# A change to a kernel

A Trainium2 kernel in raw Bass for eight cores. Each change is traced through the code before it is run; then its result is given, and at the end why.

## The inputs

The reference program's inputs, by name, type and shape, before any split over the cores:

~~~text
L0_attn_x: float32 [8, 1024, 256]
L0_attn_Wq_down: float32 [256, 1024]
L0_attn_Wk_down: float32 [256, 1024]
L0_attn_Wv_down: float32 [256, 1024]
L0_attn_Wq_up_c: float32 [64, 8]
L0_attn_Wq_up_e: float32 [64, 8]
L0_attn_Wk_up_c: float32 [64, 8]
L0_attn_Wk_up_e: float32 [64, 8]
L0_attn_Wv_up: float32 [64, 16]
L0_attn_Wc: float32 [256, 256]
L0_ffn_Win: float32 [256, 64]
L0_ffn_bin_: float32 [64]
L0_ffn_W1: float32 [64, 16]
L0_ffn_b1: float32 [64, 16]
L0_ffn_W2: float32 [64, 16]
L0_ffn_b2: float32 [64]
L0_ffn_Wout: float32 [64, 256]
L0_ffn_bout: float32 [256]
L0_c: float32 [8, 256]
L0_wmod: float32 [256, 1536]
L1_attn_W_in: float32 [1024, 256]
L1_attn_conv_w: float32 [512, 4]
L1_attn_conv_b: float32 [512]
L1_attn_A_log: float32 [16]
L1_attn_D: float32 [512]
L1_attn_W_x: float32 [96, 512]
L1_attn_W_dt: float32 [512, 64]
L1_attn_b_dt: float32 [512]
L1_attn_W_out: float32 [256, 512]
L1_ffn_W_exp: float32 [256, 1024]
L1_ffn_b_exp: float32 [1024]
L1_ffn_up_weights: float32 [10, 512, 2, 2]
L1_ffn_up_bias: float32 [1024]
L1_ffn_down_weights: float32 [10, 512, 2, 2]
L1_ffn_W_con: float32 [1024, 256]
L1_ffn_b_con: float32 [256]
L1_ffn_down_bias: float32 [256]
L1_c: float32 [8, 256]
L1_wmod: float32 [256, 1536]
~~~

## The kernel

This version passes the check below. Parts that the changes do not touch are left out, as marked.

~~~python
from contextlib import ExitStack
import concourse.bass as bass
from concourse import mybir
P = 128
ALU = mybir.AluOpType
ACT = mybir.ActivationFunctionType
F32 = mybir.dt.float32
BF16 = mybir.dt.bfloat16
I32 = mybir.dt.int32
AX_X = mybir.AxisListType.X
MASKED = -1e30
LN_EPS = 1e-5
HALF = 512
DONE = 10 ** 6
class Count:
    def __init__(self, sem, per, unit=1):
        self.sem, self.per, self.unit, self.made = sem, per, unit, 0
    def step(self, ins):
        self.made += 1
        ins.then_inc(self.sem, self.unit)
    def at(self, n):
        return n * self.unit
class After:
    def __init__(self, count, before):
        self.sem, self.step, self.count, self.before = count.sem, count.step, count, before
    def at(self, n):
        return self.count.at(self.before + n)
def adaln_kernel(nc, t):
    T, C = t["out"].shape
    H, L, DH, DE = 16, 64, 16, 8
    NT, CT, NH = T // P, C // P, T // HALF
    SCALE = float(DH) ** -0.5
    M, J = 64, 16
# ... lines 34 to 37 left out
    F = t["L1_ffn_W_expT"].shape[0]
    FT = F // P
    LOW, HIGH = P.bit_length() - 1, FT.bit_length() - 1
    LOW_W = sum(FT * 2 ** (lv + 1) for lv in range(LOW))
    PIECES = 3
    PIECE_OF = ((0, 0, 0, 1, 1, 2), (0, 1, 2, 0, 1, 0))
    KROWS = len(PIECE_OF[0]) * DH
    NEAR = KROWS + PIECES
    HG = 4
    UNITS = [(g, half) for g in range(H // HG - 2) for half in range(NH)]
    UNITS += [(g, half) for half in range(NH) for g in range(H // HG - 2, H // HG)]
    BLOCKS = [(g * HG + h, q, k) for g, half in UNITS for q in range(half * NT // NH, (half + 1) * NT // NH)
              for k in range(q + 1) for h in range(HG)]
    PER_CHUNK = 8
    CHUNKS = len(BLOCKS) // PER_CHUNK
    SPARTS = [(h, HALF // (z - a), q, a, z) for g in range(H // HG) for q in range(NT)
              for a, z in [(a, min(a + HALF, (q + 1) * P)) for a in range(0, (q + 1) * P, HALF)]
              for h in range(g * HG, (g + 1) * HG, HALF // (z - a))]
    half_ends = [n // PER_CHUNK for n, (h, q, k) in enumerate(BLOCKS) if k == q and q % 4 == 3 and h % HG == HG - 1]
    unit_starts = [0] + [end + 1 for end in half_ends[:-1]]
    MAXES, LAG = len(SPARTS) * HG // H, 2
# ... lines 59 to 66 stand in the diff
    TURN_BANKS, SUM_BANKS = (0, 1), (2, 3)
    ADDED, SUMMED, POOLED, BEHIND = (0, 2, 4, 6), (1, 5), (3, 7), DTL + 1
    Z_BANKS, Z_PLACE, Z_STEP = ((2, 3), (0, 1)), 90, 4
    XR = R + 2 * S
    TH, QU = NT // NH, HALF // 2
# ... lines 72 to 79 left out
    def max_bank(n):
        return MAX_BANKS[n % len(MAX_BANKS)] if n < MAXES else MAX_BANKS[n % 2]
    with ExitStack() as ctx:
# ... lines 83 to 85 left out
        def ev(name):
            if name not in sems:
                sems[name] = ctx.enter_context(nc.semaphore(name))
            return sems[name]
# ... lines 90 to 93 left out
        PS = ctx.enter_context(nc.psum_tensor("PS", [P, 8, 512], F32))
        ident = sb("ident", [P, P])
# ... lines 96 to 100 left out
        w_qk = sb("w_qk", [P, CT, 2, 3, H * DE])
# ... lines 102 to 120 left out
        gelu_b = sb("gelu_b", [P, FT])
        w_con = sb("w_con", [P, FT, C])
        bias_out1 = sb("bias_out1", [P, C])
        low_w = sb("low_w", [P, LOW_W])
        high_w = sb("high_w", [P, 2, HIGH, 2, 2, FT // 2])
        bexp = sb("bexp", [P, FT])
        bexp_t = sb("bexp_t", [P, 3, FT // 2])
        up_bias = sb("up_bias", [P, FT])
        cT = sb("cT", [P, 2, CT])
        mod_b = sb("mod_b", [P, 2, 4, CT])
        X = sb("X", [P, NT, C])
# ... lines 132 to 136 left out
        slots = sb("slots", [P, H * NT, 2])
        negm = sb("negm", [P, HG * NT])
        n_rest = sb("n_rest", [HG * NT, P])
        n_pieces = sb("n_pieces", [HG * NT, PIECES, P], BF16)
# ... lines 141 to 144 left out
        z_places = [low_w[:, n * DI:(n + 1) * DI] for n in range(3)]
# ... lines 146 to 149 left out
        path = cos[:, :].rearrange("p (f i) -> p f i", f=FT)
# ... lines 151 to 156 left out
        arena = sb("arena", [P, ARENA])
        def part(at, cols, dt=F32, rows=P):
            words = cols if dt == F32 else cols // 2
            assert at + words <= ARENA, (at, words)
# ... lines 161 to 168 stand in the diff
        def flat(tile):
            return tile[:, :, :].rearrange("p a n -> p (a n)")
        wmod = ((flat(X)[:, 0:6 * C], flat(w_con)[:, 0:6 * C]), (flat(w_exp)[:, 0:6 * C], low_w[:, 0:6 * C]))
        c_bc = path_half[:, :].rearrange("p (l k c) -> p l k c", l=2, k=CT)
# ... lines 173 to 177 left out
        high_t = [w_exp[:, 0, :], w_exp[:, 1, :], low_w[:, 0:FT * P]]
        xn = part(10240, NT * C).rearrange("p (i c) -> p i c", i=NT)
        normal = {1: x_in, 2: x_in, 3: xn}
        q_st = part(0, H * T, BF16).rearrange("p (h t) -> p h t", h=H)
        k_st = part(8192, H * T, BF16).rearrange("p (h t) -> p h t", h=H)
        V_COLS = NT * H * (DH + 1)
        v_flat = part(16384, V_COLS + 16)
        v_aug = v_flat[:, 0:V_COLS].rearrange("p (i h d) -> p i h d", i=NT, h=H)
        P_AT, P_RING = 16384 + V_COLS + 16, 4
        rope_e, rope_r, qk_rest = [], [], []
        for at in (8192, P_AT):
            rope_e.append(part(at, T))
            rope_r.append(part(at + T, T))
            qk_rest.append(part(at + 2 * T, 2 * T).rearrange("p (e t) -> p e t", e=2))
# ... lines 192 to 194 left out
        piece_at += [part(P_AT + 4 * T + T // 2 * i, T, BF16) for i in range(2 * PIECES)]
        pieces = [[piece_at[2 * (m * PIECES + n):2 * (m * PIECES + n) + 2] for n in range(PIECES)] for m in range(2)]
        pT = [part(P_AT + i * PER_CHUNK * P, PER_CHUNK * P) for i in range(P_RING)]
        y_at = part(P_AT + P_RING * PER_CHUNK * P, NT * C).rearrange("p (i c) -> p i c", i=NT)
        oT = [part(P_AT + P_RING * PER_CHUNK * P + NT * C + HALF * i, HALF) for i in range(1)]
        o_rec = recip[:, :, :].rearrange("p a i -> p (a i)").rearrange("p (i h) -> p i h", h=HG)
        yT = part(0, CT * T).rearrange("p (k t) -> p k t", k=CT)
        h_r = [part(T * i, T) for i in range(HRING - 1)] + [cos[:, :]]
        bb = [part(T * (HRING - 1 + i), T) for i in range(2)]
        xs = part(0, DTL * T).rearrange("p (d t) -> p d t", d=DTL)
        at = T * (HRING + 1)
        dt_t = part(at, DTL * T).rearrange("p (d t) -> p d t", d=DTL)
        dtx = part(at + DTL * T, DTL * T).rearrange("p (d t) -> p d t", d=DTL)
        y_s = part(at + 2 * DTL * T, NT * DI).rearrange("p (i d) -> p i d", i=NT)
        at += 3 * DTL * T
        u_r = [part(at + i * T, T) for i in range(URING)]
        a_psum = [PS[:, b:b + 2, :].rearrange("p a n -> p (a n)") for b in ABANKS]
        x_rows = dtx[0:XR, 3]
        front = [[part(first + i * QU, QU) for i in range(7)] for first in (2 * T, at - NT * DI // 2)]
        s0, g0, g0_v = ([f[n] for f in front] for n in range(3))
        r0 = [f[3:] for f in front]
        r0_v = [[part(8 * T + i * QU, QU) for i in range(2)], [path_half[:, i * QU:(i + 1) * QU] for i in range(2)]]
        yg = [part((2 + i) * DI, DI) for i in range(2)]
        ygT = [part((4 + i) * DI, DI).rearrange("p (d t) -> p d t", d=DTL) for i in range(2)]
        gl = part(0, FT * T).rearrange("p (f t) -> p f t", f=FT)
# ... lines 220 to 228 left out
        ones_d = dram("ones_d", (P, 384), BF16)
# ... lines 230 to 247 left out
        q_stacks_in = count("q_stacks_in", 2 * len(PIECE_OF[0]), 16)
        k_stacks_in = count("k_stacks_in", 2 * len(PIECE_OF[0]) + 1, 16)
        smax_psum = count("smax_psum", len(SPARTS))
        smax_read = count("smax_read", len(SPARTS))
        negm_ready = count("negm_ready", H // HG)
        negm_T = count("negm_T", H // HG)
        negm_split = count("negm_split", H // HG)
        negm_in = count("negm_in", PIECES * H // HG, 16)
# ... lines 256 to 258 left out
        oT_ready = count("oT_ready", NH * H // HG)
        o_psum = count("o_psum", NH * H // HG)
        o_read = count("o_read", NH * H // HG)
        gated = count("gated", 3)
        w_con_ready = count("w_con_ready", FT // 2)
# ... lines 264 to 284 left out
        def by_norm(name, per):
            c = count(name, len(NORMS) * per)
            return {n: [After(c, NORMS.index((n, h)) * per) for h in range(NH)] for n in (1, 2, 3)}
# ... lines 288 to 305 left out
        f_psum = count("f_psum", FT * NH)
        f_ready = count("f_ready", FT * NH)
# ... lines 308 to 312 left out
        def begins(eng, name):
            names = list(last_of)
            for c, n in last_of[names[names.index(name) - 1]]:
                eng.wait_ge(c.sem, c.at(n))
# ... lines 317 to 324 left out
        def advance(parts, until):
            while True:
                first = min(parts, key=lambda part: part[0])
# ... lines 328 to 335 left out
        def at_step(st):
            return RATE * (st - FRONT_STEP)
        def own_step(engine, eng, ins):
            o = own[engine]
            o.step(ins)
            eng.wait_ge(o.sem, o.at(o.made))
        block = ctx.enter_context(nc.Block())
        @block.sync
        def _(sp):
            sp.dma_start(cT[:, :, :].rearrange("p l k -> p (l k)"), t["cT"]).then_inc(ev("c_loaded"), 16)
            for k in range(CT):
                sp.dma_start(wmod[0][k][:, 0:2 * C], t["L0_wmod"][k * P:(k + 1) * P, 0:2 * C]).then_inc(
                    ev("mod_a_loads"), 16)
            for h in range(NH):
                x_loaded[h].step(sp.dma_start(x_in[:, half_tiles(h), :], tokens(t["x"], h)))
            for m, n in enumerate("qkv"):
                sp.dma_start(wT[m], t[f"W{n}T"].rearrange("(k p) c -> p k c", p=P)).then_inc(
                    ev(f"{n}_loads"), 16)
            sp.dma_start(cos[:, :], t["cos"]).then_inc(ev("rope_loads"), 16)
            sp.dma_start(sin[:, :], t["sin"]).then_inc(ev("rope_loads"), 16)
            for k in range(CT):
                sp.dma_start(wmod[0][k][:, 2 * C:], t["L0_wmod"][k * P:(k + 1) * P, 2 * C:]).then_inc(ev("mod_loads"), 16)
                sp.dma_start(wmod[1][k], t["L1_wmod"][k * P:(k + 1) * P, :]).then_inc(ev("mod_loads"), 16)
            sp.wait_ge(ev("ones_row_set"), 1)
            sp.dma_start(ones_d, ones_row).then_inc(ev("ones_out"), 16)
            def load(name, dst, src):
                sp.dma_start(dst, src).then_inc(ev(name), 16)
            def by_rows(name):
                return t[name].rearrange("(k p) n -> p k n", p=P)
            load("attn_loads", w_c[:, :, :], by_rows("L0_attn_Wc"))
# ... lines 366 to 372 stand in the diff
            def stack_piece(m, n, e):
                stack = (q_st, k_st)[m]
                for i in range(ROWS):
                    if PIECE_OF[m][i] == n:
                        rows = slice(ROWS * e + i, KROWS, 2 * ROWS)
                        (q_stacks_in, k_stacks_in)[m].step(sp.dma_start(stack[rows], pieces[m][n][e]))
            for e in range(2):
# ... lines 380 to 396 stand in the diff
            load("high_loads", up_bias[:, :], t["up_bias"])
            sp.wait_ge(ev("gates_ready"), 1)
            load("down_loads", w_con[:, :, :], by_rows("L1_ffn_W_con"))
            load("down_loads", bias_out1[:, :], t["L1_ffn_b_con"].partition_broadcast(P))
            load("down_loads", dn_bias, t["L1_ffn_down_bias"].partition_broadcast(P))
            load("ssm_loads", a_neg[:, :], t["L1_attn_A_log"].partition_broadcast(P))
            load("ssm_loads", w_in1[:, :, :], by_rows("L1_attn_W_inT"))
            load("ssm_loads", conv_w[:, :, :], by_rows("L1_attn_conv_w"))
            load("ssm_loads", conv_b[:, :], t["conv_b"])
            load("ssm_loads", b_dt[:, :], t["b_dt"])
            load("ssm_loads", d_all[:, :], t["L1_attn_D"].partition_broadcast(P))
            load("ssm_loads", w_x[:, :, 0:R + 2 * S], by_rows("L1_attn_W_xT"))
            load("ssm_loads", w_dt[:, :], t["L1_attn_W_dtT"])
            load("ssm_loads", w_out1[:, :, :], by_rows("L1_attn_W_outT"))
            sp.wait_ge(ev("up_paths"), 1)
            load("down_loads", low_w[:, :], t["down_low"])
            for hg in range(H // HG):
                wait(negm_split, hg + 1)
                for n in range(PIECES):
                    row = KROWS + n
                    negm_in.step(sp.dma_start(
                        q_st[row:row + 1, hg * HG:(hg + 1) * HG].rearrange("n h t -> n (h t)"),
                        n_pieces[:, n, :]))
            for h in range(NH):
                wait(x_rows_ready[h], 1)
                b_out[h].step(sp.dma_start(b_d[:, half_cols(h)], x_rows[R:R + S, half_cols(h)]))
            for h in range(NH):
                wait(b_out[h], 1)
            for s in range(S):
# ... lines 426 to 430 left out
                bb_in[s % 2].step(sp.dma_start(bb[(s + 1) % 2], b_d[s].partition_broadcast(P)))
        @block.gpsimd
        def _(pool):
            pool.memset(ones_row, 1.0).then_inc(ev("ones_row_set"), 1)
            pool.memset(ident[:, :], 0.0).then_inc(ev("made"), 1)
            pool.memset(mask_qk[:, :], 0.0).then_inc(ev("made"), 1)
            pool.memset(mask_kq[:, :], 0.0).then_inc(ev("made"), 1)
            pool.memset(slots[:, :, :], MASKED).then_inc(ev("made"), 1)
            pool.wait_ge(ev("made"), 4)
            pool.affine_select(out=ident[:, :], in_=ident[:, :], compare_op=ALU.not_equal, fill=1.0, base=0,
                               pattern=[[-1, P]], channel_multiplier=1).then_inc(ev("made"), 1)
            pool.affine_select(out=mask_qk[:, :], in_=mask_qk[:, :], compare_op=ALU.is_ge, fill=MASKED, base=0,
                               pattern=[[-1, P]], channel_multiplier=1).then_inc(ev("made"), 1)
            pool.affine_select(out=mask_kq[:, :], in_=mask_kq[:, :], compare_op=ALU.is_ge, fill=MASKED, base=0,
                               pattern=[[1, P]], channel_multiplier=-1).then_inc(ev("made"), 1)
            pool.wait_ge(ev("made"), 7)
            pool.tensor_copy(identb[:, :], ident[:, :]).then_inc(ev("made"), 1)
            def paths(done, low_first):
                size, at = FT * 2, 0
                entry = low_w[:, 0:size]
                for n in range(1, LOW):
                    new = FT * 2 ** (n + 1)
                    at += FT * 2 ** n
                    w = low_w[:, at:at + new]
                    to = (path[:, :, :].rearrange("p f i -> p (f i)") if n % 2 == 0 else path_half[:, :])[:, 0:new]
                    if low_first:
                        r = 2 ** n
                        o, i, v = (z.rearrange("p (f h r) -> p f h r", f=FT, h=2) for z in (to, w, to))
                        for h in range(2):
                            ins = pool.tensor_tensor(o[:, :, h], i[:, :, h],
                                                     entry.rearrange("p (f r) -> p f r", f=FT), ALU.mult)
# ... lines 462 to 469 left out
            def high_level(x, side, m, scratch, done):
# ... lines 471 to 474 left out
                pieces = [(a, slice(a * step, (a + 1) * step)) for a in range(FT // 2 // step)]
                if step == 1:
                    pieces = [(None, slice(0, FT // 2))]
# ... lines 478 to 483 left out
                t0, t1, t2 = (z[:, 0:FT // 2 * n].rearrange("p (a c) -> p a c", a=FT // 2) for z in scratch)
# ... lines 485 to 498 left out
                steps_done[done] = steps_done.get(done, 0) + 1
                pool.wait_ge(ev(done), steps_done[done])
            steps_done = {}
            pool.wait_ge(ev("gates_ready"), 1)
# ... lines 503 to 509 stand in the diff
            gated.step(pool.tensor_tensor(w_out0[:, :], w_out0[:, :], gates[:, 1, :], ALU.mult))
            pool.wait_ge(ev("high_loads"), 64)
            pool.wait_ge(ev("down_loads"), 64)
            pool.wait_ge(ev("up_copied"), FT // 2 + 1)
# ... lines 514 to 527 left out
            def steps(h):
                yield place(h, 20)
                pool.wait_ge(ln_hT[1][h].sem, ln_hT[1][h].at(CT))
                rows = X[:, half_tiles(h), :]
                x_biased[h].step(pool.tensor_tensor(rows, rows, bias_out0[:, :].unsqueeze(1).broadcast_to([P, TH, C]),
                                                    ALU.add))
            advance(due([steps(h) for h in range(NH)]), DONE - 1)
            def add_scaled(m):
                s, i = m // DTL, 2 * (m % DTL) + 1
                if i in POOLED:
                    j = POOLED.index(i)
                    pool.wait_ge(y_scaled.sem, y_scaled.at(m + 1))
                    if s:
                        done = (s - 1) * len(POOLED) + j + 1
                        pool.wait_ge(y_pooled.sem, y_pooled.at(done))
                    else:
                        pool.wait_ge(d_read[i // TH].sem, d_read[i // TH].at(i % TH + 1))
                    y_pooled.step(pool.tensor_tensor(y_s[:, i], y_s[:, i], scaled_t[m % DTL], ALU.add))
            for s in range(S):
                pool.wait_ge(bb_in[s % 2].sem, bb_in[s % 2].at(s // 2 + 1))
                for d in range(DTL):
                    n = s * DTL + d
                    if s == 0:
                        for h in range(NH):
                            pool.wait_ge(dtx_ready[h].sem, dtx_ready[h].at(d + 1))
                    if n >= URING:
                        pool.wait_ge(h_ready.sem, h_ready.at(n - URING + 1))
# ... lines 555 to 559 left out
            for h in range(NH):
                pool.wait_ge(ln_hT[3][h].sem, ln_hT[3][h].at(CT))
                rows = X[:, half_tiles(h), :]
                x_biased1.step(pool.tensor_tensor(rows, rows, bias_out1[:, :].unsqueeze(1).broadcast_to([P, TH, C]),
                                                  ALU.add))
        @block.scalar
        def _(act):
# ... lines 567 to 570 left out
            act.wait_ge(ev("mod_b_ready"), 1)
            act.wait_ge(norm_ready.sem, norm_ready.at(1))
            for i in range(1, NT, 2):
                xn_odd.step(A(xn[:, i], x_in[:, i], ACT.Identity, bias=norm[:, 5, i:i + 1], scale=norm[:, 4, i:i + 1]))
            for g in range(NH):
                act.wait_ge(hT_psum.sem, hT_psum.at((g + 1) * NT // NH))
# ... lines 577 to 579 left out
            act.wait_ge(hT_ready.sem, hT_ready.at(CT * NH))
            begins(act, "qkv")
            def first_piece(u):
                m, e = divmod(u, 2)
                if e:
                    act.wait_ge(roped.sem, roped.at(m + 1))
                    src = rope_e[m]
                else:
                    act.wait_ge(qk_psum.sem, qk_psum.at(3 * m + 1))
                    src = qk_psum_c(m)
                piece1.step(A(pieces[m][0][e], src, ACT.Copy))
            def second_piece(u):
                m, e = divmod(u, 2)
                act.wait_ge(rest1.sem, rest1.at(u + 1))
                piece2.step(A(pieces[m][1][e], qk_rest[m][:, e], ACT.Copy))
# ... lines 595 to 602 stand in the diff
            act.wait_ge(ev("mod_done"), 1)
# ... lines 604 to 609 stand in the diff
            def up_product(r):
                act.wait_ge(ev("up_psum"), r + 1)
                A(X[:, 2 * r:2 * r + 2, :].rearrange("p f c -> p (f c)"), PS[:, 5, :], ACT.Copy).then_inc(
                    ev("up_copied"), 1)
                if r == FT // 2 - 1:
                    A(bexp[:, :], PS[:, 4, 0:FT], ACT.Copy).then_inc(ev("up_copied"), 1)
# ... lines 616 to 619 left out
            def wait(c, n):
                act.wait_ge(c.sem, c.at(n))
            def norm_odd(n, h):
                act.wait_ge(ev("mod_b_ready"), 2)
# ... lines 624 to 673 left out
            for r in range(FT // 2):
# ... lines 675 to 687 left out
            for g in range(CHUNKS):
                st = g + LEAD
                if st >= UP_TURNS and (st - UP_TURNS) % 2 == 1 and (st - UP_TURNS) // 2 < 4:
                    up_turned((st - UP_TURNS) // 2)
                advance(parts, at_step(st))
                act.wait_ge(s_psum.sem, s_psum.at(g + 1))
                if g >= P_RING:
                    act.wait_ge(pv_done.sem, pv_done.at(g - P_RING + 1))
# ... lines 696 to 699 left out
            def scale_states(m):
                s, i = m // DTL, 2 * (m % DTL) + 1
                wait(h_T, s * NT + i + 1)
                if s and i in SUMMED:
                    wait(y_summed, (s - 1) * len(SUMMED) + SUMMED.index(i) + 1)
                elif s:
                    wait(y_pooled, (s - 1) * len(POOLED) + POOLED.index(i) + 1)
                y_scaled.step(A(scaled_t[m % DTL], whole(TURN_BANKS[i % 2]), ACT.Copy, scale=c_t[:, i, s:s + 1]))
            act.wait_ge(ev("a_exp"), 2)
            for s in range(S):
                for d in range(DTL):
                    n = s * DTL + d
                    if n >= 2:
                        act.wait_ge(h_ready.sem, h_ready.at(n - 1))
# ... lines 714 to 724 left out
            act.wait_ge(a_ready.sem, a_ready.at(S * DTL))
            act.wait_ge(z_kept.sem, z_kept.at(NT))
            for i in range(NT + 1):
                if i < NT:
                    z_ready.step(A(z_tiles[i], z_tiles[i], ACT.Silu))
                if i >= 1:
                    j = i - 1
                    act.wait_ge(ygT_psum.sem, ygT_psum.at(j + 1))
                    if j >= 2:
                        act.wait_ge(res_psum.sem, res_psum.at(j - 1))
# ... lines 735 to 738 left out
            for g in range(NH):
                for f in range(FT):
                    n = g * FT + f
# ... lines 742 to 745 left out
                    act.wait_ge(f_psum.sem, f_psum.at(n + 1))
                    f_ready.step(A(gl[:, f, g * HALF:(g + 1) * HALF], PS[:, n % 4, :], ACT.Gelu,
                                   bias=gelu_b[:, f:f + 1]))
            for n, stored in enumerate(x_stored):
                act.wait_ge(x_added.sem, x_added.at(NT + 2 * n + 2))
                stored.step(act.dma_start(t["out"].rearrange("(i p) c -> p i c", p=P)[:, 2 * n:2 * n + 2, :],
                                          X[:, 2 * n:2 * n + 2, :]))
            for c in x_stored:
                act.wait_ge(c.sem, c.at(1))
        @block.vector
        def _(dve):
# ... lines 757 to 766 left out
            def folded(m):
                dve.wait_ge(ev("fold_psum"), m + 1)
                for k in range(CT):
                    src = PS[:, 4 + 2 * m + k, 0:384].rearrange("p (a n j) -> p a n j", a=8, n=3)
                    for n in range(3):
                        dst = w_qk[:, k, m, n, :].rearrange("p (r a h) -> p h a r", a=8, h=2)
                        for h in range(2):
                            last = V.tensor_copy(dst[:, h], src[:, :, n, DE * h:DE * h + DE])
                last.then_inc(ev("folded"), 1)
            def folded_v():
                dve.wait_ge(ev("fold_psum"), 3)
                V.tensor_copy(w_v[:, :, :].rearrange("p k c -> p (k c)"), PS[:, 5, :]).then_inc(ev("folded"), 1)
            def modulation(first, scales, shifts):
                dst = mod_b[:, :, :, :].rearrange("p l n k -> p (l n) k")[:, first:first + 2 * scales.shape[1], :]
                V.tensor_scalar(dst[:, 0::2], scales, 1.0, None, ALU.add)
                V.tensor_copy(dst[:, 1::2], shifts).then_inc(ev("mod_b_ready"), 1)
            def later_modulations():
                dve.wait_ge(ev("made"), MADE)
                dve.wait_ge(ev("mod_psum"), 2)
                diagonal = ident[:, :].unsqueeze(1).broadcast_to([P, 2 * CT, P])
# ... lines 787 to 799 left out
            def inverse_root(ready, rows, chain):
                var, less_half, bits, y, r, less_mean = (norm[:, i, rows] for i in range(6))
                chain(V.tensor_scalar(var, mv[:, rows, 1], LN_EPS, None, ALU.add))
# ... lines 803 to 810 left out
                ready.step(V.scalar_tensor_tensor(out=less_mean, in0=mv[:, rows, 0], scalar=-1.0, in1=r,
                                                  op0=ALU.mult, op1=ALU.mult))
            def normalize(x, chain):
# ... lines 814 to 821 left out
                dve.wait_ge(xn_even.sem, xn_even.at(NT // 2))
            def normalize_input(chain):
                for h in range(NH):
                    dve.wait_ge(x_loaded[h].sem, x_loaded[h].at(1))
# ... lines 826 to 832 left out
            rotated_columns()
            normalize_input(own_)
            dve.wait_ge(ev("c_silu"), 1)
            V.tensor_copy(c_bc.rearrange("p l k c -> p (l k) c"),
# ... lines 837 to 843 stand in the diff
                wait(res_psum, n * NT + i + 1)
                x_added.step(V.tensor_tensor(X[:, i], X[:, i], PS[:, bank, 0:C], ALU.add))
                if n == 0 and i % TH:
                    wait(x_added, i)
# ... lines 848 to 863 left out
            def rest(u):
                m, e = divmod(u, 2)
# ... lines 866 to 870 left out
            def third_piece(u):
                m, e = divmod(u, 2)
                wait(piece2, u + 1)
                wait(rest1, u + 1)
                piece3.step(V.tensor_tensor(pieces[m][2][e], qk_rest[m][:, e], pieces[m][1][e],
                                            ALU.subtract))
            rest(0)
            dve.wait_ge(ev("rope_loads"), 32)
            times_cos(0)
# ... lines 880 to 887 stand in the diff
            folded_v()
            rest(3)
            third_piece(3)
            later_modulations()
            clamp_gates()
            wait(piece3, 4)
            def spread_w2():
                dve.wait_ge(ev("made"), MADE)
                dve.wait_ge(ev("ffn0_loads"), 16 * 3)
                for j in range(J_PE):
                    last = V.tensor_scalar(diag_w2[:, j], ident[:, :], w2[:, j:j + 1], None, ALU.mult)
                last.then_inc(ev("diag_ready"), 1)
            begins(dve, "attend")
            wait(q_stacks_in, 2 * len(PIECE_OF[0]))
            v_one = v_aug[:, :, :, DH:DH + 1].rearrange("p i h o -> p (i h) o")
            V.memset(v_one, 1.0)
            V.memset(v_flat[:, V_COLS:V_COLS + 16], 0.0)
            def row_maxima(n):
                h, heads, q, a, z = SPARTS[n]
                wait(smax_psum, n + 1)
# ... lines 908 to 921 stand in the diff
                negm_split.step(V.tensor_tensor(n_pieces[:, 2], n_rest[:, :], n_pieces[:, 1], ALU.subtract))
            def outputs_to_sbuf(n):
                wait(pv_done, half_ends[n] + 1)
                if n:
                    wait(o_psum, n)
                oT_ready.step(V.tensor_copy(oT[0], PS[:, 4, :]))
            def divide(n):
                hg, half = UNITS[n]
                wait(o_psum, n + 1)
                o = PS[:, 5, :].rearrange("p (i h d) -> p i h d", i=4, h=HG)
                own_(V.reciprocal(o_rec, o[:, :, :, DH]))
                for i in range(4):
                    ins = V.tensor_tensor(
                        y_at[:, 4 * half + i, hg * HG * DH:(hg + 1) * HG * DH].rearrange("p (h d) -> p h d", h=HG),
                        o[:, i, :, 0:DH], o_rec[:, i, :].unsqueeze(2).broadcast_to([P, HG, DH]), ALU.mult)
                o_read.step(ins)
            def residuals(h, psum, added, source):
                for p in range(2):
                    rows = slice(h * TH + 2 * p, h * TH + 2 * p + 2)
                    wait(psum, p + 1)
                    added.step(V.tensor_tensor(X[:, rows, :], source[:, rows, :], pair(FRONT[h][p]), ALU.add))
# ... lines 943 to 1008 left out
            def down_weights():
                for r in range(FT // 2):
                    yield DOWN_PLACE + 5 * r + 2
                    dve.wait_ge(ev("down_psum"), r + 1)
                    w_con_ready.step(V.tensor_tensor(w_con[:, 2 * r:2 * r + 2, :], pair(DOWN_BANKS[r % 2]),
# ... lines 1014 to 1028 stand in the diff
                if g - 1 in half_ends:
                    divide(half_ends.index(g - 1))
            advance(parts, DONE - 1)
            def add_y(s, i):
                n = s * len(ADDED) + ADDED.index(i)
# ... lines 1034 to 1055 left out
            for i in range(NT + 2):
                if i + AHEAD < len(ADDED):
                    add_y(S - 1, ADDED[i + AHEAD])
                if i < NT:
                    wait(z_ready, i + 1)
                    if i in SUMMED:
                        wait(y_summed, (S - 1) * len(SUMMED) + SUMMED.index(i) + 1)
                    elif i in POOLED:
                        wait(y_pooled, (S - 1) * len(POOLED) + POOLED.index(i) + 1)
                    else:
                        wait(y_added, (S - 1) * len(ADDED) + ADDED.index(i) + 1)
                    if i >= 2:
                        wait(ygT_psum, i - 1)
                    y = whole(SUM_BANKS[SUMMED.index(i)]) if i in SUMMED else y_s[:, i]
# ... lines 1070 to 1080 left out
        def _(pe):
            mm, tr = nc.tensor.matmul, nc.tensor.transpose
# ... lines 1083 to 1088 left out
            pe.wait_ge(ev("made"), MADE)
# ... lines 1090 to 1095 left out
            def fold(m, out):
                w = 32 if m == 2 else 48
                for k in range(CT):
                    for a in range(8):
                        last = mm(out(k)[:, a * w:(a + 1) * w], wT[m][:, a, k * P:(k + 1) * P], bd[:, m, 0:w],
                                  start=True, stop=True)
                return last
            def turn_xn(g):
                for i in range(g * NT // NH, (g + 1) * NT // NH):
                    c = (xn_even, xn_odd)[i % 2]
                    pe.wait_ge(c.sem, c.at(i // 2 + 1))
                    for k in range(CT):
                        last = tr(PS[:, 2 * k + g, (i % 4) * P:(i % 4 + 1) * P],
                                  xn[:, i, k * P:(k + 1) * P], ident[:, :])
                    hT_psum.step(last)
            pe.wait_ge(ev("q_loads"), 16)
            pe.wait_ge(ev("bd_ready"), 4)
            fold(0, lambda k: PS[:, 4 + k]).then_inc(ev("fold_psum"), 1)
            pe.wait_ge(ev("mod_b_ready"), 1)
# ... lines 1115 to 1122 stand in the diff
            begins(pe, "qkv")
            for m in range(2):
# ... lines 1125 to 1130 stand in the diff
                    if m and n == 2:
                        wait(qk_e_read, 1)
                    for g in range(NH):
                        for k in range(CT):
# ... lines 1135 to 1139 left out
            fold(2, lambda k: PS[:, 5, k * C:(k + 1) * C]).then_inc(ev("fold_psum"), 1)
# ... lines 1141 to 1143 left out
            for b, (l, kind) in enumerate(MOD_ROWS):
# ... lines 1145 to 1154 left out
            def values(i):
                if i == 0:
                    pe.wait_ge(ev("folded"), 3)
                if i >= 2:
                    wait(v_ready, i - 1)
                for k in range(CT):
                    last = mm(PS[:, V_BANKS[i % 2], 0:C], hT[:, k, i * P:(i + 1) * P], w_v[:, k, :],
                              start=(k == 0), stop=(k == CT - 1))
                v_psum.step(last)
            def up_product(r):
# ... lines 1165 to 1170 stand in the diff
                    pe.wait_ge(ev("up_copied"), r)
                for f in (2 * r, 2 * r + 1):
                    mm(PS[:, 4, f:f + 1], path[:, f, :], bexp[:, f:f + 1], start=True, stop=True)
                    last = mm(PS[:, 5, (f % 2) * C:(f % 2 + 1) * C], path[:, f, :], X[:, f, :], start=True, stop=True)
                last.then_inc(ev("up_psum"), 1)
            def turn_up(r):
                if r == 0:
                    pe.wait_ge(ev("up_levels"), HIGH)
                    pe.wait_ge(ev("down_levels"), HIGH)
                    wait(negm_split, H // HG)
# ... lines 1181 to 1183 left out
                for f in range(4):
                    last = tr(PS[:, 6 + r % 2, f * P:(f + 1) * P], X[:, f0 + f, k * P:(k + 1) * P], ident[:, :])
# ... lines 1186 to 1191 left out
                for f in (2 * r, 2 * r + 1):
                    last = mm(PS[:, DOWN_BANKS[r % 2], (f % 2) * C:(f % 2 + 1) * C], path[:, f, :], w_con[:, f, :],
                              start=True, stop=True)
                last.then_inc(ev("down_psum"), 1)
# ... lines 1196 to 1208 stand in the diff
                bank = max_bank(n)
                diag = z == (q + 1) * P
                for i in range(heads):
                    at, end = i * (z - a), (i + 1) * (z - a)
                    last = mm(PS[:, bank, at:end], q_st[0:KROWS, h + i, q * P:(q + 1) * P], k_st[0:KROWS, h + i, a:z],
# ... lines 1214 to 1217 left out
            def scores(g, part_of):
                if g >= 2 and part_of == 0:
                    wait(p_ready, g - 1)
                for n in range(part_of * PER_CHUNK // 2, (part_of + 1) * PER_CHUNK // 2):
                    h, q, k = BLOCKS[PER_CHUNK * g + n]
                    o = PS[:, 2 * (g % 2) + n // 4, (n % 4) * P:(n % 4 + 1) * P]
                    last = mm(o, k_st[0:NEAR, h, k * P:(k + 1) * P], q_st[0:NEAR, h, q * P:(q + 1) * P],
                              start=True, stop=k < q)
                    if k == q:
                        last = mm(o, identb[:, :], mask_kq[:, :], start=False, stop=True)
                if part_of:
                    s_psum.step(last)
            def turn(n):
# ... lines 1231 to 1236 stand in the diff
            def times_v(g, part_of):
                if g == 0 and part_of == 0:
                    pe.wait_ge(ev("up_copied"), FT // 2 + 1)
                if part_of == 0:
                    wait(p_ready, g + 1)
                start = PER_CHUNK * g + part_of * PER_CHUNK // 2
                for n in range(start, start + PER_CHUNK // 2):
                    h, q, k = BLOCKS[n]
                    half, r = UNITS.index((h // HG, q // TH)), 32 * (h % HG)
                    if half and k == 0 and q % 4 == 0 and r == 0:
                        wait(oT_ready, half)
                    v = (k * H + h) * (DH + 1)
# ... lines 1249 to 1253 left out
            def norm_half(n, h):
                for i in range(h * TH, (h + 1) * TH):
                    wait((ln_even, ln_odd)[i % 2][n][h], (i - h * TH) // 2 + 1)
                    for k in range(CT):
                        last = tr(PS[:, LN_BANKS[n][h][k], (i - h * TH) * P:(i - h * TH + 1) * P],
                                  normal[n][:, i, k * P:(k + 1) * P], ident[:, :])
                ln_xT[n][h].step(last)
            def turn_x(h, i):
# ... lines 1262 to 1264 left out
                for d in range(DTL):
                    last = tr(PS[:, DBANKS[i % 2], d * P:(d + 1) * P], xs[:, d, at:at + P], ident[:, :])
                d_psum[h].step(last)
            def steps(h):
                cols = half_cols(h)
                yield place(h, 1)
                wait(o_read, UNITS.index((H // HG - 1, h)) + 1)
# ... lines 1272 to 1276 left out
                for k in range(CT):
                    for i in range(TH):
                        last = tr(PS[:, FRONT[h][k], i * P:(i + 1) * P], y_at[:, h * TH + i, k * P:(k + 1) * P], ident[:, :])
# ... lines 1280 to 1308 left out
                for i in range(TH):
                    rows = slice(M * (i // 2), M * (i // 2) + M)
                    last = mm(PS[:, FRONT[h][i // 2], (i % 2) * C:(i % 2 + 1) * C], g0[h][rows, (i % 2) * P:(i % 2 + 1) * P],
                              w_out0[rows, :], start=True, stop=True)
# ... lines 1313 to 1339 left out
                for d in range(DTL):
# ... lines 1341 to 1349 left out
                    if d == 0:
                        for i in range(TH):
                            at = (h * TH + i) * P
                            last = tr(PS[:, FRONT[h][1], i * 2 * S:(i + 1) * 2 * S], x_rows[R:XR, at:at + P],
                                      ident[R:XR, R:XR])
                        c_psum[h].step(last)
                    turn_x(h, d)
            def gate_of_x(i):
                if i % TH >= 2:
                    wait(z_kept, i - 1)
                elif i < TH:
                    wait(w_con_ready, FT // 2)
# ... lines 1362 to 1370 left out
                    gate_of_x(i)
            def down_weights():
                for r in range(FT // 2):
                    yield DOWN_PLACE + 5 * r
# ... lines 1375 to 1390 stand in the diff
                    if 0 <= g < CHUNKS:
# ... lines 1392 to 1400 stand in the diff
                    if 0 <= g - LAG < CHUNKS:
                        times_v(g - LAG, part_of)
                    if maxima and MAX_PER_STEP * j + 2 + part_of < MAXES:
                        scores_for_max(hg * MAXES + MAX_PER_STEP * j + 2 + part_of)
# ... lines 1405 to 1409 left out
            def sum_states(s, i):
                bank = SUM_BANKS[SUMMED.index(i)]
                if s == 0:
                    mm(whole(bank), ident[:, :], y_s[:, i], start=True, stop=False)
                wait(y_scaled, s * DTL + i // 2 + 1)
                y_summed.step(mm(whole(bank), ident[:, :], scaled_t[i // 2], start=False, stop=(s == S - 1)))
            def turned_used(n):
                s, i = divmod(n, NT)
# ... lines 1418 to 1421 left out
            for s in range(S):
                wait(h_ready, (s + 1) * DTL)
                for i in range(NT):
# ... lines 1425 to 1431 left out
                    for d in range(DTL):
                        last = tr(PS[:, TURN_BANKS[n % len(TURN_BANKS)], d * P:(d + 1) * P],
                                  h_r[(s * DTL + d) % HRING][:, i * P:(i + 1) * P], ident[:, :])
# ... lines 1435 to 1437 left out
            for i in range(NT + 2):
                if i == 2:
                    wait(gated, 3)
                if 1 <= i <= NT:
# ... lines 1442 to 1445 left out
                    for d in range(DTL):
                        last = tr(PS[:, 6 + j % 2, d * P:(d + 1) * P], yg[j % 2][:, d * P:(d + 1) * P], ident[:, :])
# ... lines 1448 to 1459 left out
            for g in range(NH):
                for f in range(FT):
                    n = g * FT + f
# ... lines 1463 to 1472 left out
            wait(w_con_ready, FT // 2)
            for i in range(NT):
                wait(f_ready, FT * (i // 4 + 1))
                if i >= 4:
                    wait(x_added, NT + i - 3)
                for f in range(FT):
                    last = mm(PS[:, 4 + i % 4, 0:C], gl[:, f, i * P:(i + 1) * P], w_con[:, f, :],
                              start=(f == 0), stop=(f == FT - 1))
                res_psum.step(last)
        wrong = {n: c.made for n, c in counts if c.per is not None and c.made != c.per}
# ... lines 1483 to 1519 left out
def kernel(**inputs):
# ... lines 1521 to 1546 left out
    rows = [np.asarray(inputs[f"L0_ffn_{n}"]) for n in ("bin_", "b2", "W1", "b1", "W2", "Wout")]
    rows = np.concatenate([r.reshape(r.shape[0], -1) for r in rows], axis=1)
    give("ffn0_rows", np.concatenate([rows, rows], axis=0))
    up = [[np.asarray(inputs[f"L0_attn_{n}"]) for n in names] for names in
          (("Wq_up_c", "Wq_up_e"), ("Wk_up_c", "Wk_up_e"), ("Wv_up",))]
    L, DE = up[0][0].shape
    blocks = np.zeros((2, L, 3, 3, 2, DE), up[0][0].dtype)
    for head in range(2):
        for m in range(2):
            for part in range(2):
                blocks[head, :, m, part, head] = up[m][part]
# ... lines 1558 to 1564 left out
    T, DE = x.shape[1], 8
    inv = (1.0 / np.float32(10000.0) ** (np.arange(0, DE, 2, dtype=np.float32) / np.float32(DE))).astype(np.float32)
    angle = (np.arange(T, dtype=np.float32)[:, None] * inv[None, :]).astype(np.float32)
    rows = np.repeat(np.concatenate([angle, angle], axis=1).T, 16, axis=0)
    give("cos", np.cos(rows).astype(np.float32))
    give("sin", np.sin(rows).astype(np.float32))
# ... lines 1571 to 1574 left out
~~~

## The check

Each version is built for the chip and then run in the instruction-level simulator with its race detector on. The run must end, and the outputs must be finite and agree with the reference within bounds. A version can fail by a data race, a semaphore race, a deadlock, NaN or inf, wrong values, a read of memory that it has not written, or a refusal by the build. The simulator fills memory that was never written with NaN and refuses most reads of bytes that still belong to an earlier tile.

## Change 1, to the kernel above

~~~diff
--- before.py
+++ after.py
@@ -59,8 +59,8 @@
     MAX_PER_STEP, LEAD = 4, 13
     MAX_STEPS = -(-MAXES // MAX_PER_STEP)
     STEPS = LEAD + CHUNKS + LAG + 1
-    UP_TURNS = H // HG * (MAX_STEPS + 2) + 4
-    V_STEP, V_BANKS, UP_STEPS = 0, (4, 5), (8, 10, 12, 14)
+    UP_TURNS = H // HG * MAX_STEPS + 22
+    V_BANKS, UP_STEPS = (4, 5), (6, 7, 8, 9)
     MADE, SSM_LOADS = 8, 9
     J_PE = J - 6
     HRING, URING, ABANKS, OUT_BANKS = 8, 4, (4, 6), (4, 5)
@@ -161,8 +161,8 @@
             v = arena[0:rows, at:at + words]
             return v if dt == F32 else v.bitcast(dt)
         at = 0
-        wT = [part(at + 8 * C * m, 8 * C).rearrange("p (k c) -> p k c", k=8) for m in range(2)]
-        at += 2 * 8 * C
+        wT = [part(at, 8 * C).rearrange("p (k c) -> p k c", k=8) for at in (0, 12288)]
+        at = 12288 + 8 * C
         wT.append(w_in1[:, :, :].rearrange("p k n -> p (k n)").rearrange("p (k c) -> p k c", k=8))
         ones_row = part(at, 384, BF16)
         at += 192
@@ -366,7 +366,6 @@
             load("ffn0_loads", w_in0[:, :, :], by_rows("L0_ffn_Win"))
             load("ffn0_loads", ffn0_rows[:, :], t["ffn0_rows"])
             load("ffn0_loads", bias_out0[:, :], t["L0_ffn_bout"].partition_broadcast(P))
-            sp.wait_ge(ev("ones_out"), 16)
             ROWS = len(PIECE_OF[0])
             def wait(c, n):
                 sp.wait_ge(c.sem, c.at(n))
@@ -380,17 +379,18 @@
                 for n in range(PIECES):
                     wait((piece1, piece2, piece3)[n], e + 1)
                     stack_piece(0, n, e)
-            k_stacks_in.step(sp.dma_start(k_st[KROWS:NEAR].rearrange("n h t -> n (h t)"),
-                                        ones_d.rearrange("a c -> (a c)").rearrange("(n x) -> n x", n=PIECES)))
+            sp.wait_ge(ev("ones_out"), 16)
             for e in range(2):
                 for n in range(PIECES):
                     wait((piece1, piece2, piece3)[n], 3 + e)
                     stack_piece(1, n, e)
+            k_stacks_in.step(sp.dma_start(k_st[KROWS:NEAR].rearrange("n h t -> n (h t)"),
+                                        ones_d.rearrange("a c -> (a c)").rearrange("(n x) -> n x", n=PIECES)))
             wait(k_stacks_in, 2 * len(PIECE_OF[0]) + 1)
             sp.wait_ge(ev("mod_b_ready"), 2)
             sp.wait_ge(ev("mod_done"), 1)
+            load("low_loads", low_w[:, :], t["up_low"])
             load("up_loads", X[:, :, :], by_rows("L1_ffn_W_expT"))
-            load("up_loads", low_w[:, :], t["up_low"])
             load("high_loads", high_w[:, 0].rearrange("p l i j a -> p (l i j a)"), t["up_high"])
             load("high_loads", high_w[:, 1].rearrange("p l i j a -> p (l i j a)"), t["down_high"])
             load("high_loads", bexp[:, :], t["b_exp"])
@@ -503,7 +503,7 @@
             pool.wait_ge(ev("attn_loads"), 16)
             gated.step(pool.tensor_tensor(w_c[:, :, :], w_c[:, :, :],
                                           gates[:, 0:1, :].broadcast_to([P, CT, C]), ALU.mult))
-            pool.wait_ge(ev("up_loads"), 32)
+            pool.wait_ge(ev("low_loads"), 16)
             paths("up_paths", True)
             pool.wait_ge(ev("ffn0_loads"), 16 * 3)
             own_step("pool", pool, pool.tensor_tensor(bias_out0[:, :], bias_out0[:, :], gates[:, 1, :], ALU.mult))
@@ -595,8 +595,8 @@
             first_piece(0)
             second_piece(0)
             first_piece(1)
+            second_piece(1)
             first_piece(2)
-            second_piece(1)
             second_piece(2)
             first_piece(3)
             second_piece(3)
@@ -604,6 +604,8 @@
             A(gates[:, :, :].rearrange("p g c -> p (g c)"), PS[:, 0:2, :].rearrange("p a n -> p (a n)"),
               ACT.Copy).then_inc(ev("gates_copied"), 1)
             for i in range(NT):
+                if i == 0:
+                    act.wait_ge(q_stacks_in.sem, q_stacks_in.at(2 * len(PIECE_OF[0])))
                 act.wait_ge(v_psum.sem, v_psum.at(i + 1))
                 ins = A(v_aug[:, i, :, 0:DH], PS[:, V_BANKS[i % 2], 0:C].rearrange("p (h d) -> p h d", h=H), ACT.Copy)
                 v_ready.step(ins)
@@ -837,7 +839,6 @@
                           cT[:, :, :].rearrange("p l k -> p (l k)").unsqueeze(2).broadcast_to([P, 2 * CT, P])).then_inc(
                               ev("c_spread"), 1)
             folded(0)
-            folded(1)
             def wait(c, n):
                 dve.wait_ge(c.sem, c.at(n))
             def add_residuals(n, i, bank):
@@ -880,8 +881,9 @@
             third_piece(0)
             turned(0)
             rest(1)
+            folded(1)
+            third_piece(1)
             rest(2)
-            third_piece(1)
             times_cos(1)
             third_piece(2)
             turned(1)
@@ -908,14 +910,15 @@
                 parts = PS[:, max_bank(n), 0:heads * (z - a)].rearrange("p (h k) -> p h k", h=heads)
                 smax_read.step(V.tensor_reduce(
                     slots[:, h * NT + q:(h + heads - 1) * NT + q + 1:NT, a // HALF:a // HALF + 1], parts, AX_X, ALU.max))
-            def split_maxima(hg):
+            def negate_maxima(hg):
                 wait(smax_read, (hg + 1) * MAXES)
                 negm_ready.step(V.tensor_reduce(negm[:, :], slots[:, hg * HG * NT:(hg + 1) * HG * NT, :],
                                                 AX_X, ALU.max, negate=True))
+            def split_maxima(hg):
                 wait(negm_T, hg + 1)
                 if hg:
                     wait(negm_in, PIECES * hg)
-                rows = PS[0:HG * NT, 6, 0:P]
+                rows = PS[0:HG * NT, 5, 0:P]
                 own_(V.tensor_copy(n_pieces[:, 0], rows))
                 own_(V.tensor_tensor(n_rest[:, :], rows, n_pieces[:, 0], ALU.subtract))
                 own_(V.tensor_copy(n_pieces[:, 1], n_rest[:, :]))
@@ -1014,15 +1017,18 @@
                                                      gates[:, 3:4, :].broadcast_to([P, 2, C]), ALU.mult))
             parts = due([steps(h) for h in range(NH)] + [down_weights()])
             for st in range(STEPS):
-                hg, j = divmod(st, MAX_STEPS + 2)
+                hg, j = divmod(st, MAX_STEPS)
+                ended = j == 0 and 1 <= hg <= H // HG
                 if st == UP_TURNS:
                     spread_w2()
                 advance(parts, at_step(st))
-                if hg < H // HG and j < MAX_STEPS:
+                if ended:
+                    negate_maxima(hg - 1)
+                if hg < H // HG:
                     for n in range(MAX_PER_STEP * j, min(MAX_PER_STEP * (j + 1), MAXES)):
                         row_maxima(hg * MAXES + n)
-                if hg < H // HG and j == MAX_STEPS:
-                    split_maxima(hg)
+                if ended:
+                    split_maxima(hg - 1)
                 g = st - LEAD - LAG
                 if g in half_ends:
                     outputs_to_sbuf(half_ends.index(g))
@@ -1115,8 +1121,6 @@
             for g in range(NH):
                 turn_xn(g)
             pe.wait_ge(hT_ready.sem, hT_ready.at(CT * NH))
-            pe.wait_ge(ev("k_loads"), 16)
-            fold(1, lambda k: PS[:, 6 + k]).then_inc(ev("fold_psum"), 1)
             pe.wait_ge(ev("folded"), 1)
             def wait(c, n):
                 pe.wait_ge(c.sem, c.at(n))
@@ -1125,6 +1129,8 @@
                 for n in range(3):
                     bank = ((0, 2, 4), (6, 0, 2))[m][n]
                     if m and n == 0:
+                        pe.wait_ge(ev("k_loads"), 16)
+                        fold(1, lambda k: PS[:, 6 + k]).then_inc(ev("fold_psum"), 1)
                         pe.wait_ge(ev("folded"), 2)
                     if m and n == 1:
                         wait(rest1, 1)
@@ -1165,6 +1171,7 @@
                 if r == 0:
                     wait(v_ready, NT)
                     pe.wait_ge(ev("up_paths"), 1)
+                    pe.wait_ge(ev("up_loads"), 16)
                     pe.wait_ge(ev("gates_copied"), 1)
                     pe.wait_ge(ev("high_loads"), 64)
                 else:
@@ -1196,13 +1203,14 @@
             begins(pe, "attend")
             wait(rest1, 4)
             wait(q_stacks_in, 2 * len(PIECE_OF[0]))
+            pe.wait_ge(ev("mod_b_ready"), 2)
+            for i in range(NT):
+                values(i)
             wait(k_stacks_in, 2 * len(PIECE_OF[0]) + 1)
             pe.wait_ge(ev("gates_copied"), 1)
             pe.wait_ge(ev("mod_b_ready"), 2)
             def scores_for_max(n):
                 h, heads, q, a, z = SPARTS[n]
-                if n % MAXES == 0 and n:
-                    wait(negm_split, n // MAXES)
                 ring = len(MAX_BANKS) if n < MAXES else 2
                 if n >= ring:
                     wait(smax_read, n - ring + 1)
@@ -1231,6 +1239,8 @@
                 wait(oT_ready, n + 1)
                 if n:
                     wait(o_read, n)
+                if negm_T.made:
+                    wait(negm_split, negm_T.made)
                 for i in range(4):
                     last = tr(PS[:, 5, i * P:(i + 1) * P], oT[0][:, i * P:(i + 1) * P], ident[:, :])
                 o_psum.step(last)
@@ -1375,16 +1385,14 @@
                     down_product(r)
             parts = due([steps(h) for h in range(NH)] + [down_weights(), gates_of_x()])
             for st in range(STEPS):
-                hg, j = divmod(st, MAX_STEPS + 2)
-                if V_STEP <= st < V_STEP + NT:
-                    values(st - V_STEP)
+                hg, j = divmod(st, MAX_STEPS)
                 if st in UP_STEPS:
                     up_product(UP_STEPS.index(st))
                 if st >= UP_TURNS and (st - UP_TURNS) % 2 == 0 and (st - UP_TURNS) // 2 < 4:
                     turn_up((st - UP_TURNS) // 2)
                 advance(parts, at_step(st))
                 g = st - LEAD
-                maxima = hg < H // HG and j < MAX_STEPS
+                maxima = hg < H // HG
                 if g in unit_starts:
                     wait(negm_in, PIECES * (UNITS[unit_starts.index(g)][0] + 1))
                 for part_of in range(2):
@@ -1392,9 +1400,12 @@
                         scores(g, part_of)
                     if maxima and MAX_PER_STEP * j + part_of < MAXES:
                         scores_for_max(hg * MAXES + MAX_PER_STEP * j + part_of)
-                if hg < H // HG and j == MAX_STEPS:
-                    wait(negm_ready, hg + 1)
-                    negm_T.step(tr(PS[0:HG * NT, 6, 0:P], negm[:, :], ident[:, :]))
+                if j == 0 and 1 <= hg <= H // HG:
+                    wait(negm_ready, hg)
+                    pe.wait_ge(ev("up_copied"), FT // 2)
+                    if o_psum.made:
+                        wait(o_read, o_psum.made)
+                    negm_T.step(tr(PS[0:HG * NT, 5, 0:P], negm[:, :], ident[:, :]))
                 if g - LAG - 1 in half_ends:
                     turn(half_ends.index(g - LAG - 1))
                 for part_of in range(2):
~~~

### Trace

1. Hunks in order.
- Constants: UP_TURNS becomes 4*MAX_STEPS+22, UP_STEPS (6,7,8,9), V_STEP is gone.
- Arena: wT[1] moves to word 12288, ones_row to 14336.
- sync: the `ones_out` wait moves behind the q stacks, the ones DMA into k_st behind the k stacks; low_w loads first, under `low_loads`.
- gpsimd: waits `low_loads` 16 instead of `up_loads` 32.
- scalar: second_piece(1) precedes first_piece(2); a q_stacks_in wait stands before the v copies.
- vector: folded(1) moves behind rest(1); split_maxima is cut into negate_maxima and split_maxima; rows come from bank 5; steps per head group drop from MAX_STEPS+2 to MAX_STEPS.
- tensor: fold(1) sits inside m=1, n=0; up_product waits `up_loads`; values(i) run before the loop; scores_for_max loses its negm_split wait; turn gains one; negm_T goes to bank 5 with waits on up_copied and o_read.

2. Sizes. Units index q with `q % 4` and `y_at[:, 4 * half + i, ...]`, so NT=8, NH=2, T=1024; C=256, CT=2, FT=8. SPARTS per head group for q=0..7 is 1+2+4+4+(4+1)+(4+2)+(4+4)+(4+4)=38. MAXES=38, MAX_STEPS=10. BLOCKS is 16*36=576, CHUNKS=72, STEPS=88. Units take 5 chunks (first half) or 13 (second), in the order 5,13,5,13,5,5,13,13. half_ends = 4,17,22,35,40,45,58,71.

3. Arena. wT[0] is 0..2048, wT[1] 12288..14336, ones_row 14336..14528, xn 10240..12288. q_st is 0..8192 and k_st 8192..16384. Can a q stack overwrite wT[1] before the late fold(1)? No, it is now outside q_st. Can a k stack? Its first waits piece1 >= 3, which needs qk_psum 4, issued by PE after fold(1) and `folded` 2. ones_row is inside k_st, and `sp.wait_ge(ev("ones_out"), 16)` precedes the k stacks. The homes of the first six pieces are left out, so nothing is concluded from them.

4. Does moving fold(1) make a cycle? PE issues the m=0 products, then fold(1) into banks 6,7, then waits `folded` 2. Vector reaches folded(1) after rest(1), which needs scalar's first_piece(1), which needs only roped 1. Scalar's second_piece(1) needs rest1 2, met before folded(1). first_piece(2) then needs qk_psum 4, which follows. That chain runs forward.

5. `low_loads`: paths reads only low_w as source, and one DMA gives 16. X is first read by PE in up_product, under `pe.wait_ge(ev("up_loads"), 16)`. high_loads has four loads, 64. Fine on the printed lines; a hidden wait for up_loads 32 cannot be excluded.

6. values before the loop use banks 4,5. `folded` 3 covers folded_v's read of bank 5; mod_b_ready 2 was added; v_ready i-1 gives the two-bank reuse. up_product(0) waits v_ready 8. The v region is guarded by q_stacks_in on scalar too.

7. Bank 5 at st=10 (hg=1, j=0). PE issues scores_for_max 38 and 39, then waits negm_ready 1 and up_copied 4. The bank-5 copy of r=3 is the fourth increment, so that drain is covered. o_psum.made is 0. negm_T.made becomes 1. PE then issues maxima 40, 41. Vector: negate(0), row_maxima 38..41, split(0). Number 40 comes without any wait on split(0), since no turn falls at st=10. This trip completes.

8. Next trip, st=20 (hg=2, j=0), with g = 20-13 = 7 on PE. `if g - LAG - 1 in half_ends`: 7-2-1 = 4, which is half_ends[0]. Block n=39 (h=3, q=3, k=3) gives 39//8 = 4, confirming it. So turn(0) is issued in the same step as the second negm_T. Does the new wait in turn suit the order on both engines?

9. PE at st=20 in code order:
- first part loop: scores(7,·) with scores_for_max(76) and (77);
- wait negm_ready 2, transpose, negm_T.made = 2;
- turn(0): `wait(oT_ready, n + 1)`, then `if negm_T.made: wait(negm_split, negm_T.made)`, that is negm_split >= 2;
- only afterwards the second part loop: times_v, then scores_for_max(76+2) and (76+3).

10. Vector at st=20 in code order:
- negate_maxima(1), giving negm_ready 2;
- `for n in range(MAX_PER_STEP * j, ...)`: row_maxima(76), (77), (78), (79);
- split_maxima(1), the only place that raises negm_split to 2.
row_maxima(78) begins with `wait(smax_psum, n + 1)`, that is 79. smax_psum counts one per scores_for_max (its per is len(SPARTS)); PE has issued numbers 0..77, so it stands at 78.

11. The cycle: vector needs smax_psum 79, from scores_for_max(78), which PE issues after turn(0). PE stands in turn(0) for negm_split 2, from split_maxima(1), which vector issues after row_maxima(79). Each engine's instruction stream is sequential and a wait blocks what follows. Could another engine break it? negm_split is stepped only in split_maxima and smax_psum only by PE. Is vector's oT_ready 1 available? outputs_to_sbuf(0) runs at st=19 (g=4), so PE passes that wait and reaches the fatal one. Timing plays no part.

12. Remaining places. Later negm_T at st=30 and 40 meet no turn (turns are at st=20,33,38,51,56,61,74,87), so only st=20 coincides. unit_starts need negm_in 3, 6, 9, 12 at st=13, 31, 49, 54, behind splits at 10, 20, 30, 40; in order, if st=20 were passed. Dropping the negm_split wait in scores_for_max matches the move from bank 6 to bank 5, though MAX_BANKS is left out.

13. Weighing. The arena and load moves show no fault on printed lines. The wait in turn(0) against vector's row_maxima-then-split order closes a two-engine cycle at step 20 on every schedule. The forecast is that PE and vector stop there for ever and the run ends in a deadlock.

Verdict before the run: it deadlocks (chance of passing: 3 in 100).

### Result

The version deadlocked.

~~~text
DeadlockException: Deadlock detected!
simulate(): machine quiescent with 17 timeline(s) still parked — deadlock:
  Core 0: PE waits for DVE, DVE waits for PE.
  Core 0: PE is stuck at I-3583 (Matmult, kernel.py:1245): negm_split (Sem129) is 1 and must be >= 2. DVE I-1801 (TensorTensor, kernel.py:925) would add 1, but comes 6 instructions after I-1790, where DVE is stuck; 2 more instructions would add to it.
  Core 0: DVE is stuck at I-1790 (TensorReduce, kernel.py:911): smax_psum (Sem125) is 78 and must be >= 79. PE I-3597 (Matmult, kernel.py:1224) would add 1, but comes 12 instruction
~~~

## Trying a fix

Steps 9 to 11 found it: PE's `negm_split` 1 of 2 is the wait in turn(0), DVE's `smax_psum` 78 of 79 is row_maxima(78). Running split_maxima(1) before the row maxima opens the cycle and keeps bank 5 guarded; the message is cut after "12 instruction".

~~~diff
--- before.py
+++ after.py
@@ -1025,9 +1025,8 @@
                 if ended:
                     negate_maxima(hg - 1)
+                    split_maxima(hg - 1)
                 if hg < H // HG:
                     for n in range(MAX_PER_STEP * j, min(MAX_PER_STEP * (j + 1), MAXES)):
                         row_maxima(hg * MAXES + n)
-                if ended:
-                    split_maxima(hg - 1)
                 g = st - LEAD - LAG
                 if g in half_ends:
~~~

split_maxima(1) now needs only `negm_T` 2. PE issues that after scores 76 and 77, whose `smax_read` waits end at 76, already reached at step 19. Then turn(0) passes and scores 78 and 79 follow. Steps 10, 30 and 40 also run forward, and no count or space total changes. The remaining risk is a fault beyond step 20, in left-out lines or bank sharing, that the deadlock hid. Chance of passing: 85 in 100.

The patched version deadlocked.

~~~text
DeadlockException: Deadlock detected!
simulate(): machine quiescent with 9 timeline(s) still parked — deadlock:
  Core 0: ACT waits for PE, PE waits for ACT.
  Core 0: ACT is stuck at I-835 (Activation, kernel.py:641): yT_psum (Sem142) is 0 and must be >= 1. PE I-4745 (Matmult, kernel.py:1288) would add 1, but comes 5 instructions after I-4740, where PE is stuck; 3 more instructions would add to it.
  Core 0: PE is stuck at I-4740 (EventSemaphore, just before kernel.py:1288): w_exp_ready (Sem235) is 1 and must be >= 4. ACT I-842 (Activation, kernel.py:620) would add 1, but comes 4 instructions after I-835, where ACT is stuck; 2 more instructions would add to it.
[cut]
~~~

### A second try, on top of the first

The first fault is gone: turn(0) passed, and a later fault that it hid now shows. The message is cut after two entries. ACT lacks `yT_psum` 1, PE lacks `w_exp_ready` 4 before its `y_at` transposes. `UP_TURNS` is 4 * 10 + 22 = 62, so PE calls turn_up at 62, 64, 66, 68 and ACT up_turned at 63, 65, 67, 69. `w_exp_ready` at 1 puts ACT between steps 63 and 65, inside `advance`, ahead of up_turned(1), likely the I-842 that adds the second count. PE's wait stands in front of the transposes that ACT needs. The change moved the turns from 4 * 12 + 4 = 52. They have to finish before the front steps; the offset 12 gives 52 again, with copies at 53 to 59, leaving the front's places and guards alone.

~~~diff
--- before.py
+++ after.py
@@ -60,5 +60,5 @@
     MAX_STEPS = -(-MAXES // MAX_PER_STEP)
     STEPS = LEAD + CHUNKS + LAG + 1
-    UP_TURNS = H // HG * MAX_STEPS + 22
+    UP_TURNS = H // HG * MAX_STEPS + 12
     V_BANKS, UP_STEPS = (4, 5), (6, 7, 8, 9)
     MADE, SSM_LOADS = 8, 9
~~~

ACT makes all four `w_exp_ready` counts by step 59, before the `yT_psum` wait, so PE can reach the `y_at` transposes. turn_up needs `negm_split` 4, which vector makes at step 40, and banks 6 and 7 carry no maxima after step 39. No count or space changes, and 52 is the step of the passing kernel. What remains is a fault in left-out lines or in the moved loads, arena or bank 5 that the deadlocks hid. Chance of passing: 85 in 100.

The patched version passed the check.

The run confirms both repairs together: `split_maxima` runs ahead of the next group's `row_maxima`, and the turns start at step 52. The patched version was not run on a chip. It cures both cycles. It gives up the overlap of the `negm_T` transpose with those maxima and the change's later `UP_TURNS`. The first hunk was run alone and met the second deadlock; the second hunk was not run alone. The first try said that `split_maxima(1)` needs only `negm_T` 2; it also waits for `negm_in` 3, which follows `split_maxima(0)` and which PE has already waited for at step 13. Where `w_exp_ready` is stepped and PE's wait for it stand in left-out lines, so the second cause rests partly on the message. No further place shows in the printed lines.

## Why change 1 failed

The deciding rule comes from code and message: a wait blocks everything behind it on its queue, so a wait may ask only for a count whose producer is not itself behind work that the waiting queue issues later.

Before the change, the split had a step to itself at `j == MAX_STEPS`, with no `row_maxima` in it. The rows lay in bank 6, so `turn` needed no wait for the split, and `scores_for_max` held the next group's maxima back with `wait(negm_split, n // MAXES)`. The change let the split share a step with new maxima and made `turn` wait for it.

The second fault falls under the same rule. The front's transposes ask for all four copies of the up turns, so the last copy has to precede the scalar queue's wait for those transposes. The old start at step 52 ensured that.

The Trainium skill's page Debugging Trainium Hangs lists an unsatisfiable set of semaphore waits as a cause of hangs, so a chip would hang too (not run).

The trace in hindsight. The forecast was right, by the real cause of the first deadlock. Steps 8 to 11 decided it and hold. The recount gives MAXES 38, MAX_STEPS 10 and turns at 20, 33, 38, 51, 56, 61, 74, 87, as the trace has. The trace missed the second fault: step 1 lists the new `UP_TURNS`, but no step works out its value, 62, or sets it against the front steps, and step 12 looks only at the maxima, turns and units beyond step 20. Step 4 relied on the body of `rest`, which is left out. Step 3 left the homes of the first pieces open, step 5 a hidden wait for `up_loads` 32, and step 12 `MAX_BANKS`. The patched version keeps those lines, so the simulator found no fault in them there.

To carry over. When a software-pipelined schedule is compressed and a wait is keyed to a build-time count such as `negm_T.made`, list every step where the two events coincide. In each, compare the issue order on both engines, including the work placed between the producer's wait and its increment. Work out every step constant that the change moves, such as `UP_TURNS`, and check it against each phase that waits for its work; a first deadlock can hide a second.
